# A change to a kernel

A Trainium2 kernel in raw Bass. Each change is traced through the code before it is run; then its result is given, and at the end why.

## The inputs

The reference program's inputs, by name, type and shape:

~~~text
L0_attn_a_x: float32 [8, 256, 256]
L0_attn_a_q_a_w: float32 [192, 256]
L0_attn_a_q_b_w: float32 [2048, 192]
L0_attn_a_kv_a_w: float32 [128, 256]
L0_attn_a_kv_b_w: float32 [3072, 64]
L0_attn_a_o_w: float32 [256, 2048]
L0_attn_b_wq: float32 [256, 16, 128]
L0_attn_b_wk: float32 [256, 16, 128]
L0_attn_b_wv: float32 [256, 16, 128]
L0_attn_b_wo: float32 [16, 128, 256]
L0_ffn_Wg: float32 [8, 256, 256]
L0_ffn_Wu: float32 [8, 256, 256]
L0_ffn_Wd: float32 [8, 256, 256]
L0_ffn_Wr: float32 [256, 8]
L0_ffn_temperature: float32 [1]
~~~

## The kernel

This version passes the check below. Parts that the changes do not touch are left out, as marked.

~~~python
from contextlib import ExitStack
import concourse.bass as bass
from concourse import mybir
import numpy as np
ALU = mybir.AluOpType
ACT = mybir.ActivationFunctionType
AX = mybir.AxisListType.X
F32 = mybir.dt.float32
F32R = mybir.dt.float32r
P = 128
B, T, D = 8, 256, 256
N = B * T
NT = N // P
KD = D // P
G = 512
NG = N // G
TG = G // P
# ... lines 18 to 20 left out
QR, KVR, ROT, NOPE, VD = 192, 64, 64, 64, 128
E, F = 8, 256
# ... lines 23 to 26 left out
A_PASS, A_K, A_ROT, A_V, A_O = 0, 256, 320, 576, 704
A_COLS = 1216
C_COSA, C_SINA, C_COSB, C_SINB, C_IDENT, C_MASK = 0, 256, 512, 768, 1024, 1152
# ... lines 30 to 34 left out
def norm_signals(nc, ctx, c, name):
    sem = lambda n: ctx.enter_context(nc.semaphore(f"{name}_{n}"))
    v = Core()
    v.moments, v.meanvar, v.shifted, v.rstd, v.normed = c.moments, c.meanvar, c.shifted, c.rstd, c.normed
    v.stats_done, v.var_done, v.rstd_done = sem("stats_done"), sem("var_done"), sem("rstd_done")
    v.normed_done, v.turned, v.hi_done, v.lo_done = sem("normed_done"), sem("turned"), sem("hi_done"), sem("lo_done")
    return v
def norm_stats(nc, c, v, dve, s):
    for i in range(TG):
        nc.vector.bn_stats(v.moments[:, i, :], c.x[:, s * TG + i, :]).then_inc(v.stats_done, 1)
    dve.wait_ge(v.stats_done, (2 * s + 1) * TG)
    for i in range(TG):
        nc.vector.bn_aggr(v.meanvar[:, s % 2, i, :], v.moments[:, i, :]).then_inc(v.stats_done, 1)
    dve.wait_ge(v.stats_done, (2 * s + 2) * TG)
    nc.vector.tensor_scalar(v.shifted[:, s % 2], v.meanvar[:, s % 2, :, 1], EPS, None, ALU.add).then_inc(v.var_done, 1)
# ... lines 50 to 56 left out
        ins = nc.vector.tensor_scalar(v.normed[:, i, :], c.x[:, s * TG + i, :], v.meanvar[:, s % 2, i, 0:1], v.rstd[:, s % 2, i:i + 1], ALU.subtract, ALU.mult)
# ... lines 58 to 65 left out
def norm_hi(nc, c, v, act, s, banks):
    for k in range(KD):
        act.wait_ge(v.turned, KD * s + k + 1)
        nc.scalar.copy(c.xh[:, k, s * G:(s + 1) * G], banks[k]).then_inc(v.hi_done, 1)
def norm_lo(nc, c, v, dve, s, banks):
    for k in range(KD):
        dve.wait_ge(v.hi_done, KD * s + k + 1)
        g = slice(s * G, (s + 1) * G)
        nc.vector.tensor_tensor(c.xl[:, k, g], banks[k], c.xh[:, k, g].bitcast(F32), ALU.subtract).then_inc(v.lo_done, 1)
# ... lines 75 to 79 left out
def opening(nc, c, name, a, x, const, small, temperature, order, weights, stage, stage_in):
    with ExitStack() as ctx:
        sem = lambda n: ctx.enter_context(nc.semaphore(f"{name}_{n}"))
        sb = lambda n, s, d=F32: ctx.enter_context(nc.sbuf_tensor(f"{name}_{n}", s, d))
        small_in = sb("small_in", [P, KD, S_COLS])
        swapped = sb("swapped", [P, 2, G])
        x_in = [sem(f"x_in_{s}") for s in range(NG)]
        const_in, small_read, others_in, small_hi, small_lo = sem("const_in"), sem("small_read"), sem("others_in"), sem("small_hi"), sem("small_lo")
        half_set, wr_zero = sem("half_set"), sem("wr_zero")
        q1_ready, q2_ready, keys_ready = sem("q1_ready"), sem("q2_ready"), sem("keys_ready")
# ... lines 90 to 100 stand in the diff
        def _(sp):
            tiles = lambda s: slice(s * TG, (s + 1) * TG)
            rows = x.rearrange("(t p) d -> p t d", p=P)
            sp.dma_start(c.x[:, tiles(0), :], rows[:, tiles(0), :]).then_inc(x_in[0], 16)
            sp.dma_start(c.const[:], const).then_inc(const_in, 16)
            sp.dma_start(c.x[:, tiles(1), :], rows[:, tiles(1), :]).then_inc(x_in[1], 16)
            sp.dma_start(small_in[:], small).then_inc(small_read, 16)
            for s in range(2, NG):
                sp.dma_start(c.x[:, tiles(s), :], rows[:, tiles(s), :]).then_inc(x_in[s], 16)
            sp.dma_start(c.order[:], order.to_broadcast([P, E])).then_inc(others_in, 16)
            sp.dma_start(c.temperature[:], temperature.to_broadcast([P, 1])).then_inc(others_in, 16)
            sp.dma_start(stage[:], weights[0]).then_inc(stage_in, 16)
        @block.tensor
        def _(pe):
# ... lines 115 to 118 left out
            def project(s, parts):
                pe.wait_ge(norm.lo_done, KD * (s + 1))
                if s == 0:
                    pe.wait_ge(small_lo, 1)
                for m, out, read, count, ready in ((0, Q1, q1_lo, s, q1_ready), (1, Q2, q2_lo, s, q2_ready), (2, KEYS(s), swap_done, s - 1, keys_ready))[parts]:
                    after(pe, read, count)
                    col = slice(m * P, (m + 1) * P)
                    for k in range(KD):
                        ins = matmul3(nc, out, (c.sh[:, k, col], c.sl[:, k, col]), (c.xh[:, k, slot(s)], c.xl[:, k, slot(s)]), k == 0, k == KD - 1)
# ... lines 128 to 151 stand in the diff
            def split_small():
                act.wait_ge(small_read, 16)
# ... lines 154 to 164 stand in the diff
            def keys_values(s):
# ... lines 166 to 183 stand in the diff
            def stats(s):
                dve.wait_ge(x_in[s], 16)
                norm_stats(nc, c, norm, dve, s)
            def split_small():
                dve.wait_ge(small_hi, 1)
                nc.vector.tensor_tensor(c.sl[:], small_in[:, :, 0:S_WR], c.sh[:].bitcast(F32), ALU.subtract)
                nc.vector.tensor_tensor(c.wr[:, :, E:2 * E], small_in[:, :, S_WR:S_WR + E], c.wr[:, :, 0:E].bitcast(F32), ALU.subtract).then_inc(small_lo, 1)
            def queries(s):
                dve.wait_ge(q1_hi, s + 1)
                nc.vector.tensor_tensor(a.q1l[:, slot(s)], Q1, a.q1h[:, slot(s)].bitcast(F32), ALU.subtract).then_inc(q1_lo, 1)
                dve.wait_ge(q2_hi, s + 1)
# ... lines 195 to 200 stand in the diff
            norm_rows(nc, c, norm, dve, 0)
            stats(1)
            norm_lo(nc, c, norm, dve, 0, norm_banks)
            split_small()
            norm_rows(nc, c, norm, dve, 1)
# ... lines 206 to 221 stand in the diff
        def _(pool):
            def rotate(s):
                pool.wait_ge(swap_done, s + 1)
                after(pool, keys_lo, s - 1)
                rows = swapped[64:128, s % 2, :]
                times_table(nc.gpsimd, c, rows, rows, ROT_ROWS, C_SINA).then_inc(sin_done, 1)
# ... lines 228 to 233 stand in the diff
            for s in range(NG):
                if s + 2 < NG:
                    norm_rstd(nc, c, norm, pool, s + 2)
# ... lines 237 to 242 stand in the diff
def every_fourth(keys):
    return keys.rearrange("p (t i b) -> p t b i", i=32, b=4)
def in_fours(keys):
    return keys.rearrange("p (t b i) -> p t b i", i=32, b=4)
def keys_lo_parts(engine, c, a, slot):
    return engine.tensor_tensor(in_fours(a.kl[:, slot]), every_fourth(a.keys[:, slot]), in_fours(a.kh[:, slot].bitcast(F32)), ALU.subtract)
def fold_product(nc, bank, stage, h):
    r = slice(64 * h, 64 * h + 64)
    for m in range(2):
        ins = nc.tensor.matmul(bank[:, m * KVR:(m + 1) * KVR], stage[r, A_PASS + m * P:A_PASS + (m + 1) * P], stage[r, A_K:A_K + KVR], start=True, stop=True)
    return ins
# ... lines 254 to 256 left out
def fold_upper(nc, bank, stage, wh, h):
    for upper, source in fold_parts(bank, stage, wh, h):
        ins = nc.scalar.copy(upper, source)
    return ins
def fold_lower(nc, bank, stage, wh, wl, h):
    for (upper, source), (lower, _) in zip(fold_parts(bank, stage, wh, h), fold_parts(bank, stage, wl, h)):
        ins = nc.vector.tensor_tensor(lower, source, upper.bitcast(F32), ALU.subtract)
    return ins
# ... lines 265 to 267 left out
ALL_ROWS, ROT_ROWS = slice(0, P), slice(64, P)
# ... lines 269 to 272 left out
def swap_a(nc, src, swapped):
    nc.scalar.copy(swapped[64:96], src[96:128])
    return nc.scalar.copy(swapped[96:128], src[64:96])
def swap_b(nc, src, swapped):
    nc.scalar.copy(swapped[0:64], src[64:128])
    return nc.scalar.copy(swapped[64:128], src[0:64])
def times_table(engine, c, out, src, rows, col):
    return engine.tensor_tensor(by_batch(out), by_batch(src), table(c, rows, col), ALU.mult)
def after(engine, semaphore, count):
    if not isinstance(count, int) or count > 0:
        engine.wait_ge(semaphore, count)
PAIRS = 4
# ... lines 285 to 290 stand in the diff
    with ExitStack() as ctx:
# ... lines 292 to 301 stand in the diff
        mh, ml = sb("mh", [P, 2, G], F32R), sb("ml", [P, 2, G], F32R)
# ... lines 303 to 311 stand in the diff
        out_ready, out_added = sem("out_ready"), sem("out_added")
        S = lambda j: c.ps[:, j % 2, :]
        INVERSE = c.ps[:, 2, :]
        PROJ = lambda h: c.ps[:, 3 + h, :]
        MIX = c.ps[:, 5, :]
        OUT = lambda i: c.ps[:, 7 - i, :]
        FOLD = lambda it: OUT(1) if it == 1 else INVERSE
        slot_no = lambda it, s: it * NG + s
        pair_no = lambda it, s, j: (it * NG + s) * PAIRS + j
        batch_head = lambda j: (j // 2, j % 2)
        exists = lambda n, j, by: PAIRS * n + j + by < PAIRS * SLOTS
        at = lambda n: (n // NG, n % NG)
        pair_at = lambda n, j, by: moved(*at(n), j, by)
# ... lines 325 to 331 stand in the diff
        block = ctx.enter_context(nc.Block())
        @block.sync
        def _(sp):
            def load(it):
                sp.wait_ge(wo_ready, it)
                after(sp, fold_rest, it - 1)
                sp.dma_start(stage[:], weights[it]).then_inc(stage_in, 16)
# ... lines 339 to 352 left out
        def _(pe):
            def fold_query(it, n):
                pe.wait_ge(stage_in, 16 * (it + 1))
                after(pe, spread_done, n)
                fold_product(nc, FOLD(it)[:, 0:P], stage, 0).then_inc(fold_ready, 1)
# ... lines 358 to 381 stand in the diff
                if b == 0:
                    pe.wait_ge(q_lo, 2 * slot_no(it, s) + h + 1)
                after(pe, exp_done, g - 1)
                keys = slice(s * G + b * T, s * G + (b + 1) * T)
                for q in range(2):
                    rows = slice(b * T + q * P, b * T + (q + 1) * P)
                    ins = matmul3(nc, S(j)[:, q * T:(q + 1) * T], (qh[:, s % 2, h, rows], ql[:, s % 2, h, rows]), (a.kh[:, keys], a.kl[:, keys]), True, True)
                ins.then_inc(scores_ready, 1)
            def turn_inverse(n):
# ... lines 391 to 393 left out
                if fold_after(n):
                    pe.wait_ge(fold_lo, fold_after(n))
                if s == 1 and it + 1 < HP:
                    pe.wait_ge(wo_lo, it + 2)
# ... lines 398 to 411 left out
            def output(n, i, bank=None):
                (it, s), half = at(n), n // NG % 2
                if i == 0:
                    pe.wait_ge(mix_lo, n + 1)
                    if s == 0:
                        pe.wait_ge(wo_lo, it + 1)
                if bank is None:
                    bank = OUT(i)
# ... lines 420 to 426 left out
            def step(n, j):
# ... lines 428 to 438 left out
                if j == 0 and s == 1 and it + 1 < HP:
                    pe.wait_ge(spread_done, n)
                    fold_output(it + 1, INVERSE)
                if j == 2:
                    mix(n, 0)
                    mix(n, 1)
                    turn_inverse(n)
                if n == SLOTS - 1 and j == 0:
# ... lines 447 to 457 stand in the diff
                project(2, h)
            for j in range(2, PAIRS):
                scores(0, 0, j)
            fold_query(1, 0)
# ... lines 462 to 472 left out
        def _(act):
            def fold_query(it):
                act.wait_ge(fold_ready, 2 * it)
                for h in range(2):
                    ins = fold_upper(nc, FOLD(it)[:, h * P:(h + 1) * P], stage, wh[:, it % 2], h)
                ins.then_inc(fold_hi, 1)
            def fold_output(it, bank):
                act.wait_ge(wo_ready, it + 1)
                nc.scalar.copy(woh[:, it % 2, :], bank[:, 0:D]).then_inc(wo_hi, 1)
            def swap(n, h):
                act.wait_ge(rope_read, 2 * n + h + 1)
                after(act, rotated, 0 if n == 1 else 2 * n + h - 1)
                swap_a(nc, first_bank(n, h), swapped_of(n, h)).then_inc(swap_done, 1)
            def queries_hi(n, h):
                act.wait_ge(rotated, 2 * n + h + 1)
                after(act, scores_ready, PAIRS * (n - 2) + h + 3)
                nc.scalar.copy(qh[:, n % 2, h, :], raw_of(n, h)).then_inc(q_hi, 1)
            def exps(it, s, j):
                n, (b, h) = slot_no(it, s), batch_head(j)
                act.wait_ge(maxed, pair_no(it, s, j) + 1)
                after(act, squares_done, pair_no(it, s, j) - PAIRS + 1)
                after(act, inv_done, n - 1)
                for q in range(2):
                    ins = nc.scalar.activation(probs[:, j, q, :], S(j)[:, q * T:(q + 1) * T], ACT.Exp, bias=negmax[:, j, q:q + 1], accum_out=total[:, s % 2, 2 * b + q, h:h + 1])
                ins.then_inc(exp_done, 1)
            def take_inverse(n):
                act.wait_ge(inverse_ready, n + 1)
                after(act, mixed_done, n)
                nc.scalar.copy(spread[:], INVERSE).then_inc(spread_done, 1)
            def mixed_hi(n):
                act.wait_ge(mixed_done, n + 1)
                after(act, out_ready, 2 * (n - 1))
                nc.scalar.copy(mh[:, n % 2, :], mixed[:]).then_inc(mix_hi, 1)
            def step(n, j):
# ... lines 507 to 509 left out
                if exists(n, j, LEAD):
                    exps(*pair_at(n, j, LEAD))
                if j == 0 and n >= 1:
                    mixed_hi(n - 1)
                if j < 2 and n + 3 < SLOTS:
                    swap(n + 3, j)
                if j == 1 and fold_after(n):
                    fold_query(fold_after(n))
                if j == 1 and s == 1 and it + 1 < HP:
                    fold_output(it + 1, INVERSE)
                if j >= 2 and n + 3 < SLOTS:
# ... lines 521 to 542 stand in the diff
            exps(0, 1, 1)
            for n in range(SLOTS):
                for j in range(PAIRS):
                    step(n, j)
            mixed_hi(SLOTS - 1)
# ... lines 548 to 550 left out
        def _(dve):
            def fold_query(it):
                dve.wait_ge(fold_hi, it)
                for h in range(2):
                    (upper, source), _ = fold_parts(FOLD(it)[:, h * P:(h + 1) * P], stage, wh[:, it % 2], h)
                    ins = nc.vector.tensor_tensor(wl[:, it % 2, :, h, 0:KVR], source, upper.bitcast(F32), ALU.subtract)
                ins.then_inc(fold_lo, 1)
            def fold_output(it, bank):
                dve.wait_ge(wo_hi, it + 1)
                nc.vector.tensor_tensor(wol[:, it % 2, :], bank[:, 0:D], woh[:, it % 2, :].bitcast(F32), ALU.subtract).then_inc(wo_lo, 1)
            def rope(n, h):
                m = 2 * n + h
                dve.wait_ge(proj_ready, m + 1)
                after(dve, q_lo, 0 if n < 2 else h + 1 if n == 2 else m - 1)
                times_table(nc.vector, c, raw_of(n, h), first_bank(n, h), ALL_ROWS, C_COSA).then_inc(rope_read, 1)
            def sines(n, h):
# ... lines 567 to 575 stand in the diff
            def turn_squares(it, s, j):
                n = slot_no(it, s)
                dve.wait_ge(exp_done, pair_no(it, s, j) + 1)
                after(dve, landed[n % 2], LANDED * (n // 2))
                nc.vector.transpose(out=squares[n % 2][:, :, :, j, :], in_=probs[:, j].rearrange("p q (k b i) -> p b (q k) i", k=2, b=4)).then_inc(squares_done, 1)
# ... lines 581 to 589 left out
            def add_out(n, i, bank=None):
                dve.wait_ge(out_ready, 2 * n + i + 1)
                t = n % NG * TG + 2 * i
                nc.vector.tensor_tensor(c.x[:, t:t + 2, :], (OUT(i) if bank is None else bank).rearrange("p (t d) -> p t d", d=D), c.x[:, t:t + 2, :], ALU.add).then_inc(out_added, 1)
# ... lines 594 to 596 left out
            def step(n, j):
# ... lines 598 to 609 left out
                if j < 2 and n + 3 < SLOTS:
                    rope(n + 3, j)
                if j == 2 and n + 3 < SLOTS:
                    sines(n + 3, 1)
# ... lines 614 to 616 left out
                    invert(n + 1)
                if last and s >= 2 and j == 2:
                    normalise_stats(s - 2)
                if last and s >= 2 and j == 3:
# ... lines 621 to 646 stand in the diff
            turn_squares(0, 0, 2)
            turn_squares(0, 0, 3)
            invert(0)
            row_max(0, 1, 1)
            dve.wait_ge(q_lo, 4)
            turn_squares(0, 1, 0)
# ... lines 653 to 666 left out
        def _(pool):
            def rotate(n, h):
                rows, other = raw_of(n, h)[64:128], swapped_of(n, h)[64:128]
                if n < 3:
                    pool.wait_ge(sin_done, 2 * n + h + 1)
                elif h == 1:
                    pool.wait_ge(sin_done, n + 4)
                else:
                    pool.wait_ge(swap_done, 2 * n + h + 1)
                    times_table(nc.gpsimd, c, other, other, ROT_ROWS, C_SINA).then_inc(side_done, 1)
                    pool.wait_ge(side_done, n - 2)
                pool.wait_ge(rope_read, 2 * n + h + 1)
                nc.gpsimd.tensor_tensor(rows, rows, other, ALU.add).then_inc(rotated, 1)
                pool.wait_ge(rotated, 2 * n + h + 1)
            def queries_lo(n, h):
                pool.wait_ge(q_hi, 2 * n + h + 1)
                if n == 1 and h == 0:
                    pool.wait_ge(q_lo, 2)
                nc.gpsimd.tensor_tensor(ql[:, n % 2, h, :], raw_of(n, h), qh[:, n % 2, h, :].bitcast(F32), ALU.subtract).then_inc(q_lo, 1)
                pool.wait_ge(q_lo, 2 * n + h + 1)
            def widen(n):
                pool.wait_ge(inv_done, n + 1)
                after(pool, inverse_ready, n)
                nc.gpsimd.tensor_copy(wide[:], inv[:].unsqueeze(3).to_broadcast([P, TG, 2, KVR])).then_inc(wide_done, 1)
                pool.wait_ge(wide_done, n + 1)
            def mixed_lo(n):
                pool.wait_ge(mix_hi, n + 1)
                nc.gpsimd.tensor_tensor(ml[:, n % 2, :], mixed[:], mh[:, n % 2, :].bitcast(F32), ALU.subtract).then_inc(mix_lo, 1)
                pool.wait_ge(mix_lo, n + 1)
            def fold_rest_parts(it):
                pool.wait_ge(fold_hi, it)
# ... lines 698 to 706 stand in the diff
                rotate(2, h)
            for h in range(2):
                queries_lo(2, h)
            fold_rest_parts(1)
# ... lines 711 to 732 left out
def first_weights_b(nc, b):
    def upper(act):
        act.wait_ge(b.stage_in, 16)
        for part in PARTS_B:
            nc.scalar.copy(flat_b(b.wh[:, 0, part]), flat_b(b.stage[:, part])).then_inc(b.w_hi, 1)
        act.wait_ge(b.wo_in, 16)
        nc.scalar.copy(b.woh[:, 0], b.wo_stage[:]).then_inc(b.wo_hi, 1)
    def lower(dve):
        for i, part in enumerate(PARTS_B):
            dve.wait_ge(b.w_hi, i + 1)
            nc.vector.tensor_tensor(flat_b(b.wl[:, 0, part]), flat_b(b.stage[:, part]), flat_b(b.wh[:, 0, part]).bitcast(F32), ALU.subtract).then_inc(b.w_lo, 1)
        dve.wait_ge(b.wo_hi, 1)
        nc.vector.tensor_tensor(b.wol[:, 0], b.wo_stage[:], b.woh[:, 0].bitcast(F32), ALU.subtract).then_inc(b.wo_lo, 1)
    return upper, lower
def first_projections_b(nc, c, b, pe, norm):
    pe.wait_ge(b.w_lo, 1)
    pe.wait_ge(norm.lo_done, KD)
    for i, bank in enumerate(first_banks_b(c)):
# ... lines 751 to 753 left out
        ins.then_inc(b.proj_ready, 1)
def attention_b(nc, c, name, b, w_qkv, w_out, stage, wo_stage, stage_in, wo_in, own_norm, norm, ahead):
    W, SQ, LEAD = T + P, 32, 7
    LANDED = 4 * 16
    with ExitStack() as ctx:
        sem = lambda n: ctx.enter_context(nc.semaphore(f"{name}_{n}"))
        sb = lambda n, s, d=F32: ctx.enter_context(nc.sbuf_tensor(f"{name}_{n}", s, d))
        wh, wl, woh, wol = b.wh, b.wl, b.woh, b.wol
        qk = sb("qk", [P, 2, 4, G])
        swapped = sb("swapped", [P, 2, G])
        values = sb("values", [P, 2, TG, 2 * P])
# ... lines 765 to 769 left out
        w_hi, w_lo, wo_hi, wo_lo, proj_ready = b.w_hi, b.w_lo, b.wo_hi, b.wo_lo, b.proj_ready
        rope_read, rotated, values_done = sem("rope_read"), sem("rotated"), sem("values_done")
        scores_ready, maxed, exp_done, inv_done = sem("scores_ready"), sem("maxed"), sem("exp_done"), sem("inv_done")
        squares_done, landed = sem("squares_done"), [sem("landed_even"), sem("landed_odd")]
        pv_done, mix_hi, mix_lo = sem("pv_done"), sem("mix_hi"), sem("mix_lo")
        vproj_ready, out_ready, half_added, out_added = sem("vproj_ready"), sem("out_ready"), sem("half_added"), sem("out_added")
        swap_done, sin_done = sem("swap_done"), sem("sin_done")
        S = lambda j: c.ps[:, j % 2, :]
        PROJ = lambda i: c.ps[:, 3 + i % 2, :]
        VALUES = c.ps[:, 2, :]
        FIRST = first_banks_b(c)
        MIX = lambda h: c.ps[:, 5 + h, :]
        OUT = c.ps[:, 7, :]
# ... lines 783 to 813 left out
        def _(pe):
            def project(it, half, s, i):
                n = slot_no(it, s)
                if i == 0 and s == 0:
                    pe.wait_ge(w_lo, 2 * it + 1)
                pe.wait_ge(rope_read, 4 * n + i - 1)
                pe.wait_ge(swap_done, 4 * n + i - 1)
                col = slice((i // 2) * P, (i // 2) * P + P)
                g = slice(s * G, (s + 1) * G)
                for k in range(KD):
                    ins = matmul3(nc, PROJ(i), (wh[:, half, i % 2, k, col], wl[:, half, i % 2, k, col]), (c.xh[:, k, g], c.xl[:, k, g]), k == 0, k == KD - 1)
                ins.then_inc(proj_ready, 1)
# ... lines 826 to 930 left out
        def _(act):
# ... lines 932 to 942 left out
            def swap(it, s, i):
                m = 4 * slot_no(it, s) + i
                act.wait_ge(rope_read, m + 1)
                after(act, rotated, m - 1)
                swap_b(nc, PROJ(i), swapped[:, i % 2, :]).then_inc(swap_done, 1)
            def exps(it, s, j):
                g = pair_no(it, s, j)
                act.wait_ge(maxed, g + 1)
                for q in range(2):
                    ins = nc.scalar.activation(probs[:, j, span[q]], probs[:, j, span[q]], ACT.Exp, scale=-1.0, bias=negmax[:, j, q:q + 1], accum_out=total[:, j, q:q + 1])
                ins.then_inc(exp_done, 1)
# ... lines 954 to 1017 left out
        def _(dve):
# ... lines 1019 to 1024 left out
            def rope(it, s, i):
                m = 4 * slot_no(it, s) + i
                dve.wait_ge(proj_ready, m + 1)
                times_table(nc.vector, c, qk[:, s % 2, i, :], PROJ(i), ALL_ROWS, C_COSB).then_inc(rope_read, 1)
            def first_rope(i):
                dve.wait_ge(proj_ready, i + 1)
                times_table(nc.vector, c, qk[:, 0, i, :], FIRST[i], ALL_ROWS, C_COSB).then_inc(rope_read, 1)
                after(dve, rotated, i - 1)
                times_table(nc.vector, c, swapped[0:64, i % 2, :], FIRST[i][64:128], slice(64, 128), C_SINB)
                times_table(nc.vector, c, swapped[64:128, i % 2, :], FIRST[i][0:64], slice(0, 64), C_SINB).then_inc(swap_done, 1)
            def row_max(it, s, j):
                dve.wait_ge(scores_ready, pair_no(it, s, j) + 1)
                for q in range(2):
                    mask = c.const[:, C_MASK + (1 - q) * P:C_MASK + 2 * P]
                    ins = nc.vector.tensor_tensor_reduce(out=probs[:, j, span[q]], in0=S(j)[:, span[q]], in1=mask, scale=-1.0, scalar=3e38, op0=ALU.add, op1=ALU.min, accum_out=negmax[:, j, q:q + 1])
                ins.then_inc(maxed, 1)
# ... lines 1041 to 1043 left out
            def turn_squares(it, s, j):
                after(dve, landed[s % 2], LANDED * (2 * it + s // 2))
                nc.vector.transpose(out=squares[:, s % 2, :, :, j, :], in_=probs[:, j].rearrange("p (k i b) -> p b k i", k=3, b=4)).then_inc(squares_done, 1)
# ... lines 1047 to 1145 left out
        def _(pool):
# ... lines 1147 to 1152 left out
            def rotate(n):
                for i in range(4):
                    m = 4 * n + i
                    pool.wait_ge(swap_done, m + 1)
                    rows, other = qk[:, n % 2, i, :], swapped[:, i % 2, :]
                    times_table(nc.gpsimd, c, other, other, ALL_ROWS, C_SINB).then_inc(sin_done, 1)
                    pool.wait_ge(sin_done, m - 3)
                    pool.wait_ge(rope_read, m + 1)
                    nc.gpsimd.tensor_tensor(rows, rows, other, ALU.add).then_inc(rotated, 1)
# ... lines 1162 to 1165 left out
def experts(nc, c, name, weights, stage, stage_in, own_norm, ahead=(), norm=None, result=None, b=None):
    with ExitStack() as ctx:
        sem = lambda n: ctx.enter_context(nc.semaphore(f"{name}_{n}"))
        sb = lambda n, s, d=F32: ctx.enter_context(nc.sbuf_tensor(f"{name}_{n}", s, d))
# ... lines 1170 to 1177 left out
        wh, wl = sb("wh", [P, 2, 3, KD, F], F32R), sb("wl", [P, 2, 3, KD, F], F32R)
# ... lines 1179 to 1186 left out
        OUT = lambda i: c.ps[:, 4 + i, :].rearrange("p (t d) -> p t d", d=D)
# ... lines 1188 to 1454 left out
def hybrid_kernel(nc, x, const, order, small, temperature, wa, wb_qkv, wb_out, wf, out):
    with ExitStack() as ctx:
        sb = lambda n, s, d=F32: ctx.enter_context(nc.sbuf_tensor(n, s, d))
# ... lines 1458 to 1461 left out
        c.ident = c.const[:, C_IDENT:C_IDENT + P]
# ... lines 1463 to 1473 left out
        a_in, b_in, bo_in = (ctx.enter_context(nc.semaphore(n)) for n in ("a_weights_in", "b_weights_in", "b_output_weights_in"))
        f1_in, f2_in = ([ctx.enter_context(nc.semaphore(f"{f}_weights_in_{e}")) for e in ("even", "odd")] for f in ("f1", "f2"))
        stored = [ctx.enter_context(nc.semaphore(f"stored_{s}")) for s in range(NG)]
        c.moments, c.meanvar = sb("moments", [P, TG, 6]), sb("meanvar", [P, 2, TG, 2])
        c.shifted, c.rstd = sb("shifted", [P, 2, TG]), sb("rstd", [P, 2, TG])
        c.normed = sb("normed", [P, TG, D])
        norm2, norm3, norm4 = (norm_signals(nc, ctx, c, n) for n in ("norm2", "norm3", "norm4"))
        c.ps = ctx.enter_context(nc.psum_tensor("ps", [P, 8, 512], F32))
        with ExitStack() as inner:
            sa = lambda n, s, d=F32: inner.enter_context(nc.sbuf_tensor(n, s, d))
            a = Core()
            a.q1h, a.q1l, a.q2 = sa("q1h", [P, N], F32R), sa("q1l", [P, N], F32R), sa("q2", [P, N], F32R)
# ... lines 1486 to 1491 stand in the diff
        with ExitStack() as inner:
            sb, sem = lambda n, s, d=F32: inner.enter_context(nc.sbuf_tensor(n, s, d)), lambda n: inner.enter_context(nc.semaphore(f"ab_{n}"))
            b = Core()
            b.wh, b.wl = sb("b_wh", [P, 2, 3, KD, 2 * P], F32R), sb("b_wl", [P, 2, 3, KD, 2 * P], F32R)
            b.woh, b.wol = sb("b_woh", [P, 2, 2, D], F32R), sb("b_wol", [P, 2, 2, D], F32R)
            b.w_hi, b.w_lo, b.wo_hi, b.wo_lo, b.proj_ready = sem("w_hi"), sem("w_lo"), sem("wo_hi"), sem("wo_lo"), sem("proj_ready")
            b.stage, b.wo_stage, b.stage_in, b.wo_in = b_stage, bo_stage, b_in, bo_in
# ... lines 1499 to 1511 left out
    half = 64
# ... lines 1513 to 1563 left out
~~~

## The check

Each version is built for the chip and then run in the instruction-level simulator with its race detector on. The run must end, and the outputs must be finite and agree with the reference within bounds. A version can fail by a data race, a semaphore race, a deadlock, NaN or inf, wrong values, a read of memory that it has not written, or a refusal by the build. The simulator fills memory that was never written with NaN and refuses most reads of bytes that still belong to an earlier tile.

## Change 1, to the kernel above

~~~diff
--- before.py
+++ after.py
@@ -90,11 +90,13 @@
         q1_hi, q1_lo, q2_hi, q2_lo = sem("q1_hi"), sem("q1_lo"), sem("q2_hi"), sem("q2_lo")
         rope_read, swap_done, sin_done, rotated = sem("rope_read"), sem("swap_done"), sem("sin_done"), sem("rotated")
         keys_hi, keys_lo, turned, values_done = sem("keys_hi"), sem("keys_lo"), sem("turned"), sem("values_done")
-        fold_ready, fold_hi = sem("fold_ready"), sem("fold_hi")
+        fold_ready, fold_hi, fold_lo = sem("fold_ready"), sem("fold_hi"), sem("fold_lo")
         norm, norm_banks = norm_signals(nc, ctx, c, "norm1"), [c.ps[:, 0, :], c.ps[:, 1, :]]
         Q1, Q2 = c.ps[:, 2, :], c.ps[:, 3, :]
         KEYS = lambda s: c.ps[:, 4 + s % 2, :]
-        TURNED = lambda s: c.ps[:, 6 + s % 2, 0:TG * KVR]
+        TURNED = c.ps[:, 6, 0:TG * KVR]
+        SPARE = c.ps[:, 7, :]
+        FIRST = lambda h: c.ps[:, 3 - h, :]
         slot = lambda s: slice(s * G, (s + 1) * G)
         block = ctx.enter_context(nc.Block())
         @block.sync
@@ -128,24 +130,41 @@
                     ins.then_inc(ready, 1)
             def turn_keys(s):
                 pe.wait_ge(rope_read, s + 1)
-                after(pe, values_done, s - 1)
+                after(pe, values_done, s)
                 for i in range(TG):
                     t = s * TG + i
-                    ins = nc.tensor.transpose(TURNED(s)[:, i * KVR:(i + 1) * KVR], a.keys[0:KVR, t * P:(t + 1) * P], c.ident[0:KVR, 0:KVR])
+                    ins = nc.tensor.transpose(TURNED[:, i * KVR:(i + 1) * KVR], a.keys[0:KVR, t * P:(t + 1) * P], c.ident[0:KVR, 0:KVR])
                 ins.then_inc(turned, 1)
+            def fold():
+                pe.wait_ge(stage_in, 16)
+                fold_product(nc, SPARE[:, 0:P], stage, 0).then_inc(fold_ready, 1)
+                pe.wait_ge(fold_ready, 1)
+                fold_product(nc, SPARE[:, P:2 * P], stage, 1)
+                fold_output_product(nc, SPARE[:, 2 * P:], stage).then_inc(a.wo_ready, 1)
+            def first_queries(h):
+                pe.wait_ge(fold_lo, 1)
+                pe.wait_ge(a.wo_lo, 1)
+                pe.wait_ge(q2_lo, 1)
+                after(pe, a.rope_read, h)
+                after(pe, a.swap_done, h)
+                project_a(nc, a, 0, 0, h, SPARE).then_inc(a.proj_ready, 1)
+            def second_queries(h):
+                pe.wait_ge(q2_lo, NG)
+                project_a(nc, a, 0, 1, h, FIRST(h)).then_inc(a.proj_ready, 1)
             turn_rows(0)
             project(0, slice(0, 2))
             turn_rows(1)
             project(0, slice(2, 3))
+            fold()
             for s in range(1, NG):
                 if s + 1 < NG:
                     turn_rows(s + 1)
                 project(s, slice(0, 3))
                 turn_keys(s - 1)
-            pe.wait_ge(stage_in, 16)
-            pe.wait_ge(q2_lo, NG)
-            for h, bank in ((0, Q1), (1, Q2)):
-                fold_product(nc, bank, stage, h).then_inc(fold_ready, 1)
+                if s < NG - 1:
+                    first_queries(s - 1)
+            for h in range(2):
+                second_queries(h)
             turn_keys(NG - 1)
         @block.scalar
         def _(act):
@@ -154,11 +173,25 @@
                 act.wait_ge(wr_zero, 1)
                 nc.scalar.copy(c.sh[:], small_in[:, :, 0:S_WR])
                 nc.scalar.copy(c.wr[:, :, 0:E], small_in[:, :, S_WR:S_WR + E]).then_inc(small_hi, 1)
+            def fold():
+                act.wait_ge(a.wo_ready, 1)
+                for h in range(2):
+                    ins = fold_upper(nc, SPARE[:, h * P:(h + 1) * P], stage, a.wh[:, 0], h)
+                ins.then_inc(fold_hi, 1)
+                nc.scalar.copy(a.woh[:, 0, :], SPARE[:, 2 * P:]).then_inc(a.wo_hi, 1)
+            def first_swap(h):
+                act.wait_ge(a.rope_read, h + 1)
+                swap_a(nc, SPARE, a.swapped[:, h, :]).then_inc(a.swap_done, 1)
+            def first_hi(h):
+                act.wait_ge(a.rotated, h + 1)
+                nc.scalar.copy(a.qh[:, 0, h, :], a.raw[:, h, :]).then_inc(a.q_hi, 1)
             def queries(s):
                 act.wait_ge(q1_ready, s + 1)
                 nc.scalar.copy(a.q1h[:, slot(s)], Q1).then_inc(q1_hi, 1)
                 act.wait_ge(q2_ready, s + 1)
                 nc.scalar.copy(a.q2[:, slot(s)], Q2).then_inc(q2_hi, 1)
+                if s == 0:
+                    fold()
                 act.wait_ge(rope_read, s + 1)
                 after(act, rotated, s - 1)
                 swap_a(nc, KEYS(s), swapped[:, s % 2, :]).then_inc(swap_done, 1)
@@ -166,18 +199,21 @@
                 act.wait_ge(rotated, s + 1)
                 nc.scalar.copy(in_fours(a.kh[:, slot(s)]), every_fourth(a.keys[:, slot(s)])).then_inc(keys_hi, 1)
                 act.wait_ge(turned, s + 1)
-                nc.scalar.copy(a.values[:, s * TG:(s + 1) * TG, :], TURNED(s).rearrange("p (t d) -> p t d", d=KVR)).then_inc(values_done, 1)
+                nc.scalar.copy(a.values[:, s * TG:(s + 1) * TG, :], TURNED.rearrange("p (t d) -> p t d", d=KVR)).then_inc(values_done, 1)
             norm_hi(nc, c, norm, act, 0, norm_banks)
             split_small()
             for s in range(NG):
+                if s == 2:
+                    first_swap(0)
                 if s + 1 < NG:
                     norm_hi(nc, c, norm, act, s + 1, norm_banks)
                 queries(s)
                 if s >= 1:
                     keys_values(s - 1)
-            for h, bank in ((0, Q1), (1, Q2)):
-                act.wait_ge(fold_ready, h + 1)
-                fold_upper(nc, bank, stage, a.wh[:, 0], h).then_inc(fold_hi, 1)
+                if s == 2:
+                    first_swap(1)
+            first_hi(0)
+            first_hi(1)
             keys_values(NG - 1)
         @block.vector
         def _(dve):
@@ -195,6 +231,23 @@
                 nc.vector.tensor_tensor(a.q2[64:128, slot(s)], Q2[64:128], a.q2[64:128, slot(s)].bitcast(F32), ALU.subtract).then_inc(q2_lo, 1)
                 dve.wait_ge(keys_ready, s + 1)
                 times_table(nc.vector, c, a.keys[:, slot(s)], KEYS(s), ALL_ROWS, C_COSA).then_inc(rope_read, 1)
+            def fold():
+                dve.wait_ge(fold_hi, 1)
+                for h in range(2):
+                    ins = fold_lower(nc, SPARE[:, h * P:(h + 1) * P], stage, a.wh[:, 0], a.wl[:, 0], h)
+                ins.then_inc(fold_lo, 1)
+                dve.wait_ge(a.wo_hi, 1)
+                nc.vector.tensor_tensor(a.wol[:, 0, :], SPARE[:, 2 * P:], a.woh[:, 0, :].bitcast(F32), ALU.subtract).then_inc(a.wo_lo, 1)
+            def first_rope(h):
+                dve.wait_ge(a.proj_ready, h + 1)
+                times_table(nc.vector, c, a.raw[:, h, :], SPARE, ALL_ROWS, C_COSA).then_inc(a.rope_read, 1)
+            def first_sines(h):
+                dve.wait_ge(a.swap_done, h + 1)
+                rows = a.swapped[64:128, h, :]
+                times_table(nc.vector, c, rows, rows, ROT_ROWS, C_SINA).then_inc(a.sin_done, 1)
+            def first_lo(h):
+                dve.wait_ge(a.q_hi, h + 1)
+                nc.vector.tensor_tensor(a.ql[:, 0, h, :], a.raw[:, h, :], a.qh[:, 0, h, :].bitcast(F32), ALU.subtract).then_inc(a.q_lo, 1)
             nc.vector.memset(c.minus_half[:], -0.5).then_inc(half_set, 1)
             nc.vector.memset(c.wr[:].bitcast(F32), 0.0).then_inc(wr_zero, 1)
             stats(0)
@@ -206,16 +259,24 @@
             for s in range(NG):
                 if s + 2 < NG:
                     stats(s + 2)
+                if s == 2:
+                    first_rope(0)
                 if s + 1 < NG:
                     norm_lo(nc, c, norm, dve, s + 1, norm_banks)
                 if s + 2 < NG:
                     norm_rows(nc, c, norm, dve, s + 2)
                 queries(s)
+                if s == 0:
+                    fold()
+                if s == 2:
+                    first_sines(0)
+                    first_rope(1)
+                if s == 3:
+                    first_sines(1)
             dve.wait_ge(others_in, 32)
             nc.vector.reciprocal(c.inv_temperature[:], c.temperature[:])
-            for h, bank in ((0, Q1), (1, Q2)):
-                dve.wait_ge(fold_hi, h + 1)
-                fold_lower(nc, bank, stage, a.wh[:, 0], a.wl[:, 0], h)
+            first_lo(0)
+            first_lo(1)
             dve.wait_ge(keys_hi, NG)
             keys_lo_parts(nc.vector, c, a, slot(NG - 1))
         @block.gpsimd
@@ -228,6 +289,10 @@
                 pool.wait_ge(sin_done, s + 1)
                 pool.wait_ge(rope_read, s + 1)
                 nc.gpsimd.tensor_tensor(a.keys[64:128, slot(s)], a.keys[64:128, slot(s)], swapped[64:128, s % 2, :], ALU.add).then_inc(rotated, 1)
+            def first_rotate(h):
+                pool.wait_ge(a.sin_done, h + 1)
+                pool.wait_ge(a.rope_read, h + 1)
+                nc.gpsimd.tensor_tensor(a.raw[64:128, h, :], a.raw[64:128, h, :], a.swapped[64:128, h, :], ALU.add).then_inc(a.rotated, 1)
             pool.wait_ge(half_set, 1)
             norm_rstd(nc, c, norm, pool, 0)
             norm_rstd(nc, c, norm, pool, 1)
@@ -237,6 +302,9 @@
                     pool.wait_ge(norm.rstd_done, s + 3)
                 rotate(s)
                 pool.wait_ge(rotated, s + 1)
+                if s == NG - 1:
+                    for h in range(2):
+                        first_rotate(h)
                 if s >= 1:
                     pool.wait_ge(keys_hi, s)
                     keys_lo_parts(nc.gpsimd, c, a, slot(s - 1)).then_inc(keys_lo, 1)
@@ -285,6 +353,17 @@
 def moved(it, s, j, by):
     at = PAIRS * s + j + by
     return it + at // (PAIRS * NG), at // PAIRS % NG, at % PAIRS
+def project_a(nc, a, half, s, h, out):
+    g = slice(s * G, (s + 1) * G)
+    nc.tensor.matmul(out, a.wl[:, half, 0, h, :], a.q1h[:, g], start=True, stop=False)
+    nc.tensor.matmul(out, a.wh[:, half, 0, h, :], a.q1l[:, g], start=False, stop=False)
+    nc.tensor.matmul(out, a.wl[:, half, 1, h, :], a.q2[:, g], start=False, stop=False)
+    nc.tensor.matmul(out, a.wh[:, half, 1, h, :], a.q2[:, g], start=False, stop=False)
+    return nc.tensor.matmul(out, a.wh[:, half, 0, h, :], a.q1h[:, g], start=False, stop=True)
+def fold_output_product(nc, bank, stage):
+    for h in range(2):
+        ins = nc.tensor.matmul(bank[64 * h:64 * h + 64, 0:D], stage[:, A_V + h * KVR:A_V + (h + 1) * KVR], stage[:, A_O + h * D:A_O + (h + 1) * D], start=True, stop=True)
+    return ins
 def attention_a(nc, c, name, a, weights, stage, stage_in, norm, ahead):
     SQ, LEAD, SLOTS = 32, 6, HP * NG
     LANDED = 4 * 16
@@ -292,10 +371,7 @@
         sem = lambda n: ctx.enter_context(nc.semaphore(f"{name}_{n}"))
         sb = lambda n, s, d=F32: ctx.enter_context(nc.sbuf_tensor(f"{name}_{n}", s, d))
         wh, wl = a.wh, a.wl
-        woh, wol = sb("woh", [P, 2, D], F32R), sb("wol", [P, 2, D], F32R)
-        raw = sb("raw", [P, 2, G])
-        qh, ql = sb("qh", [P, 2, 2, G], F32R), sb("ql", [P, 2, 2, G], F32R)
-        swapped = sb("swapped", [P, 2, G])
+        woh, wol, raw, qh, ql, swapped = a.woh, a.wol, a.raw, a.qh, a.ql, a.swapped
         negmax, total, inv = sb("negmax", [P, PAIRS, 2]), sb("total", [P, 2, TG, 2]), sb("inv", [P, TG, 2])
         probs = sb("probs", [P, PAIRS, 2, T])
         wide, spread, mixed = sb("wide", [P, TG, 2, KVR]), sb("spread", [P, G]), sb("mixed", [P, G])
@@ -303,9 +379,9 @@
         squares = [m.rearrange("p (b g j i) -> p b g j i", b=4, g=4, j=PAIRS) for m in a.squares]
         probsT = [m.rearrange("p (a g j i) -> p a g j i", a=4, g=4, j=PAIRS) for m in (sb("probsT", [P, 2 * PAIRS * T])[:], a.probsT)]
         fold_ready, fold_hi, fold_lo, fold_rest = sem("fold_ready"), sem("fold_hi"), sem("fold_lo"), sem("fold_rest")
-        wo_ready, wo_hi, wo_lo = sem("wo_ready"), sem("wo_hi"), sem("wo_lo")
-        proj_ready, rope_read, swap_done, sin_done, side_done = sem("proj_ready"), sem("rope_read"), sem("swap_done"), sem("sin_done"), sem("side_done")
-        rotated, q_hi, q_lo = sem("rotated"), sem("q_hi"), sem("q_lo")
+        wo_ready, wo_hi, wo_lo = a.wo_ready, a.wo_hi, a.wo_lo
+        proj_ready, rope_read, swap_done, sin_done, side_done = a.proj_ready, a.rope_read, a.swap_done, a.sin_done, sem("side_done")
+        rotated, q_hi, q_lo = a.rotated, a.q_hi, a.q_lo
         scores_ready, maxed, exp_done, inv_done, wide_done, mixed_done = sem("scores_ready"), sem("maxed"), sem("exp_done"), sem("inv_done"), sem("wide_done"), sem("mixed_done")
         squares_done, landed = sem("squares_done"), [sem("landed_even"), sem("landed_odd")]
         inverse_ready, spread_done, pv_done, mix_hi, mix_lo = sem("inverse_ready"), sem("spread_done"), sem("pv_done"), sem("mix_hi"), sem("mix_lo")
@@ -325,7 +401,7 @@
         def fold_after(n):
             it, s = at(n)
             return it + 2 if s == NG - 1 and it + 2 < HP else None
-        first_bank = lambda n, h: c.ps[:, (3 + h, 5 - 3 * h)[n], :] if n < 2 else PROJ(h)
+        first_bank = lambda n, h: c.ps[:, 3 - h, :] if n == 1 else PROJ(h)
         raw_of = lambda n, h: a.keys[:, h * G:(h + 1) * G] if n == 1 else raw[:, h, :]
         swapped_of = lambda n, h: a.keys[:, (2 + h) * G:(3 + h) * G] if n == 1 else swapped[:, h, :]
         norm_banks = [PROJ(0), PROJ(1)]
@@ -358,24 +434,16 @@
                 pe.wait_ge(fold_ready, 2 * it - 1)
                 fold_product(nc, FOLD(it)[:, P:2 * P], stage, 1).then_inc(fold_ready, 1)
             def fold_output(it, bank):
-                for h in range(2):
-                    ins = nc.tensor.matmul(bank[64 * h:64 * h + 64, 0:D], stage[:, A_V + h * KVR:A_V + (h + 1) * KVR], stage[:, A_O + h * D:A_O + (h + 1) * D], start=True, stop=True)
-                ins.then_inc(wo_ready, 1)
+                fold_output_product(nc, bank, stage).then_inc(wo_ready, 1)
             def project(n, h):
                 (it, s), half = at(n), n // NG % 2
                 if s == 0:
                     after(pe, fold_lo, it)
                     after(pe, fold_rest, it)
-                free = 0 if n < 2 else h + 1 if n == 2 else 2 * n + h - 1
+                free = 3 - 3 * h if n == 2 else 2 * n + h - 1
                 after(pe, rope_read, free)
                 after(pe, swap_done, free)
-                g = slice(s * G, (s + 1) * G)
-                out = first_bank(n, h)
-                nc.tensor.matmul(out, wl[:, half, 0, h, :], a.q1h[:, g], start=True, stop=False)
-                nc.tensor.matmul(out, wh[:, half, 0, h, :], a.q1l[:, g], start=False, stop=False)
-                nc.tensor.matmul(out, wl[:, half, 1, h, :], a.q2[:, g], start=False, stop=False)
-                nc.tensor.matmul(out, wh[:, half, 1, h, :], a.q2[:, g], start=False, stop=False)
-                nc.tensor.matmul(out, wh[:, half, 0, h, :], a.q1h[:, g], start=False, stop=True).then_inc(proj_ready, 1)
+                project_a(nc, a, half, s, h, PROJ(h)).then_inc(proj_ready, 1)
             def scores(it, s, j):
                 g = pair_no(it, s, j)
                 b, h = batch_head(j)
@@ -447,11 +515,6 @@
                     pe.wait_ge(rope_read, 2 * SLOTS)
                     pe.wait_ge(swap_done, 2 * SLOTS)
                     norm_turn(nc, c, norm, pe, 0, norm_banks)
-            pe.wait_ge(stage_in, 16)
-            fold_output(0, OUT(0))
-            for n in range(2):
-                for h in range(2):
-                    project(n, h)
             for j in range(2):
                 scores(0, 0, j)
             for h in range(2):
@@ -521,22 +584,17 @@
                     queries_hi(n + 3, j - 2)
                 if n == SLOTS - 1 and j == 0:
                     norm_hi(nc, c, norm, act, 0, norm_banks)
-            fold_output(0, OUT(0))
-            swap(0, 0)
-            swap(0, 1)
             swap(1, 0)
-            queries_hi(0, 0)
+            exps(0, 0, 0)
             swap(1, 1)
-            queries_hi(0, 1)
+            exps(0, 0, 1)
             queries_hi(1, 0)
-            exps(0, 0, 0)
+            swap(2, 0)
+            exps(0, 0, 2)
             queries_hi(1, 1)
-            exps(0, 0, 1)
-            swap(2, 0)
             swap(2, 1)
-            exps(0, 0, 2)
+            exps(0, 0, 3)
             queries_hi(2, 0)
-            exps(0, 0, 3)
             queries_hi(2, 1)
             fold_query(1)
             exps(0, 1, 0)
@@ -567,9 +625,6 @@
                 dve.wait_ge(swap_done, 2 * n + h + 1)
                 rows = swapped_of(n, h)[64:128]
                 times_table(nc.vector, c, rows, rows, ROT_ROWS, C_SINA).then_inc(sin_done, 1)
-            def queries_lo(n, h):
-                dve.wait_ge(q_hi, 2 * n + h + 1)
-                nc.vector.tensor_tensor(ql[:, n % 2, h, :], raw[:, h, :], qh[:, n % 2, h, :].bitcast(F32), ALU.subtract).then_inc(q_lo, 1)
             def row_max(it, s, j):
                 dve.wait_ge(scores_ready, pair_no(it, s, j) + 1)
                 nc.vector.tensor_reduce(negmax[:, j, :], S(j).rearrange("p (q t) -> p q t", q=2), AX, ALU.max, negate=True).then_inc(maxed, 1)
@@ -621,26 +676,19 @@
                     norm_rows(nc, c, norm, dve, s - 2)
                 if last and s == 3 and j == 1:
                     norm_lo(nc, c, norm, dve, 0, norm_banks)
-            fold_output(0, OUT(0))
-            rope(0, 0)
-            rope(0, 1)
             rope(1, 0)
-            sines(0, 0)
+            row_max(0, 0, 0)
             rope(1, 1)
-            sines(0, 1)
+            row_max(0, 0, 1)
             sines(1, 0)
-            queries_lo(0, 0)
+            rope(2, 0)
+            row_max(0, 0, 2)
             sines(1, 1)
-            queries_lo(0, 1)
-            row_max(0, 0, 0)
-            row_max(0, 0, 1)
-            rope(2, 0)
             rope(2, 1)
-            row_max(0, 0, 2)
+            row_max(0, 0, 3)
             sines(2, 0)
-            row_max(0, 0, 3)
+            turn_squares(0, 0, 0)
             sines(2, 1)
-            turn_squares(0, 0, 0)
             turn_squares(0, 0, 1)
             fold_query(1)
             row_max(0, 1, 0)
@@ -698,9 +746,8 @@
                 rot = stage[:, A_ROT:A_ROT + 4 * ROT].rearrange("p (m h d) -> p m h d", m=2, h=2)
                 nc.gpsimd.tensor_tensor(wl[:, it % 2, :, :, KVR:P], rot, wh[:, it % 2, :, :, KVR:P].bitcast(F32), ALU.subtract).then_inc(fold_rest, 1)
                 pool.wait_ge(fold_rest, it)
-            for n in range(2):
-                for h in range(2):
-                    rotate(n, h)
+            for h in range(2):
+                rotate(1, h)
             for h in range(2):
                 queries_lo(1, h)
             for h in range(2):
@@ -1486,6 +1533,12 @@
             a.keys, a.kh, a.kl = sa("keys", [P, N]), sa("kh", [P, N], F32R), sa("kl", [P, N], F32R)
             a.wh, a.wl = sa("a_wh", [P, 2, 2, 2, P], F32R), sa("a_wl", [P, 2, 2, 2, P], F32R)
             a.values = sa("values", [P, NT, KVR])
+            a.woh, a.wol = sa("a_woh", [P, 2, D], F32R), sa("a_wol", [P, 2, D], F32R)
+            a.raw, a.swapped = sa("a_raw", [P, 2, G]), sa("a_swapped", [P, 2, G])
+            a.qh, a.ql = sa("a_qh", [P, 2, 2, G], F32R), sa("a_ql", [P, 2, 2, G], F32R)
+            sem = lambda n: inner.enter_context(nc.semaphore(f"aa_{n}"))
+            a.wo_ready, a.wo_hi, a.wo_lo, a.proj_ready, a.rope_read = sem("wo_ready"), sem("wo_hi"), sem("wo_lo"), sem("proj_ready"), sem("rope_read")
+            a.swap_done, a.sin_done, a.rotated, a.q_hi, a.q_lo = sem("swap_done"), sem("sin_done"), sem("rotated"), sem("q_hi"), sem("q_lo")
             a.squares, a.probsT = [f_stages[:, 0:2 * PAIRS * T], a.keys[:]], b_stages[:]
             opening(nc, c, "open", a, x, const, small, temperature, order, wa, a_stage, a_in)
             attention_a(nc, c, "aa", a, wa, a_stage, a_in, norm2, [(f_stage[:, e], wf[e], f1_in[e]) for e in range(2)])
~~~

### Trace

1. The diff, hunk by hunk.
- opening names: adds `fold_lo`; `TURNED` becomes bank 6 only; `SPARE` is bank 7; `FIRST(h)` is bank 3-h.
- opening PE: `turn_keys` waits one step tighter; adds `fold`, `first_queries`, `second_queries`; drops the fold into Q1/Q2.
- opening ACT: adds `fold`, `first_swap`, `first_hi`.
- opening DVE: adds `fold`, `first_rope`, `first_sines`, `first_lo`.
- opening Pool: adds `first_rotate`.
- helpers: `project_a`, `fold_output_product`.
- attention_a: buffers and semaphores come from `a`; `first_bank`, `free` and the PE, ACT, DVE and Pool prologues change.
- hybrid_kernel: allocates `a.woh` to `a.ql` and ten `aa_` semaphores.

2. `TURNED`: does a transpose overwrite unread values? `turn_keys(s)` now waits `values_done >= s`, so for s=3 it waits 3, which ACT raises at `keys_values(2)` in trip s=3. For s=0 there is no wait and bank 6 is unused. The single bank is covered.

3. Opening, PE against ACT and DVE, trip s=0: can `fold` block? PE has issued `project(0, slice(2, 3))`, then waits only `stage_in` 16, the last load on SP. ACT reaches `fold` after the Q2 copy and waits `a.wo_ready` 1. DVE reaches its own after `queries(0)`, whose `keys_ready` 1 came before PE's fold. No cycle arises here.

4. Trips s=1 and s=2. `first_queries(0)` waits `fold_lo` 1, `wo_lo` 1 and `q2_lo` 1; DVE gives all of them in trip 0, and `q1_lo` precedes `q2_lo` on DVE. In trip 2 DVE does `first_rope(0)` (proj_ready 1) and ACT does `first_swap(0)` (rope_read 1) before `norm_hi(3)`, which `norm_lo(3)` needs. PE `first_queries(1)` waits rope_read 1 and swap_done 1, so bank 7 is free. DVE then does `first_sines(0)` and `first_rope(1)`; ACT's `first_swap(1)` follows `keys_values(1)`, whose `turned` 2 precedes `first_queries(1)`. These progress.

5. Trip s=3 and the tail. DVE `first_sines(1)` raises sin_done to 2; Pool's `first_rotate(0)` and `(1)` wait 1 and 2, then raise rotated to 2; `first_hi` and `first_lo` follow. `first_lo` reads raw rows 64:128 written by Pool; ACT's rotated wait ahead of `q_hi` carries that order. `second_queries(0)` writes bank 3 and `(1)` bank 2 after `q2_lo` 4, and DVE's earlier read of Q1 precedes that. proj_ready ends at 4.

6. Attention prologue. `project(2,0)` writes bank 3 with free = 3: `rope(1,0)` and `swap(1,0)` are the third counts. `project(2,1)` writes bank 4 with free = 0; bank 4 was last KEYS(2), read in the previous block. DVE order `rope(1,0)`, `row_max` 0, `rope(1,1)`, `row_max` 1, `sines(1,0)` meets ACT's `swap(1,0)`, `exps` 0, `swap(1,1)`, `exps` 1, `queries_hi(1,0)` without a cycle. Pool's `rotate(1,0)` waits sin_done 3, given by `sines(1,0)`. `swap(2,0)` waits rotated 3 and rope_read 5; DVE issues `rope(2,0)` right after `sines(1,0)`. `queries_hi(2,0)` waits scores_ready 3, and the head-0 scores are pairs 0 and 2, so `qh[:, 0, 0]` is free. Counts agree.

7. First writes under the new names. `a.wh`, `a.wl`: `fold_upper` and `fold_lower` for h=0,1. `a.woh`, `a.wol`: the opening folds. `raw`, `swapped`: `first_rope` and `first_swap`; only rows 64:128 of `swapped` are read. `qh`, `ql` slot 0: `first_hi`, `first_lo`. Every read in `scores(0, 0, j)` has a writer. The space is moved: about 28 KiB joins opening, which lacks attention's `probs`, `probsT`, `wide`, `mh` and `ml`.

8. PE writes into bank 7. `fold_product` h=0 uses stage rows 0:64 and h=1 rows 64:128, which are different row tiles. `pe.wait_ge(fold_ready, 1)` stands between them. After h=1, `fold_output_product` follows with no wait, on all 128 rows, into columns 256:512 of the same bank. Can it run beside the h=1 product? The Trainium skill's PSUM page forbids two different row tiles writing one bank at once; the full-height tile includes rows 64:128, so the two cannot be wholly disjoint. The skill does not say more about this pair, so it stays a minor doubt.

9. ACT and DVE readers of bank 7 in the folds. ACT: `ins.then_inc(fold_hi, 1)` and then, with no wait, `nc.scalar.copy(a.woh[:, 0, :], SPARE[:, 2 * P:]).then_inc(a.wo_hi, 1)`, which reads bank 7 columns 256:512 on all partitions. DVE: `dve.wait_ge(fold_hi, 1)` and then `fold_lower` on `SPARE[:, h * P:(h + 1) * P]`, which reads bank 7 columns 0:256. Does anything order the woh copy with those reads? `fold_hi` is raised before the copy, and `a.wo_hi` is awaited only after both `fold_lower` calls. Nothing on DVE waits for the copy first, and ACT does not wait for `fold_lo`.

10. Does that overlap matter, since both sides only read? The Trainium skill's PSUM page states that ScalarE-read with VectorE-read on one bank and quadrant raises `PSUM_COLLISION`, disjoint columns included. The code's own habits agree: `swap_a` writes only `swapped`, yet `first_swap` waits `a.rope_read` so that ACT reads the bank after DVE. The replaced folds gave each head its own bank (Q1, Q2) and handed that bank from ACT to DVE. Timing favours overlap: stage is the last load, so DVE is likely parked at `fold_hi` when it rises, just as ACT starts the woh copy.

11. Other readers of bank 7: `first_rope` and `first_swap` are ordered by `a.rope_read`; PE's next write waits `fold_lo` and `wo_lo`. Those close.

12. Weighing. Semaphore counts, first writes and progress hold on the printed lines. The one pair without an order is ACT's woh copy against DVE's `fold_lower` on bank 7, a PSUM bank conflict in the first fold, met before any later value is formed. The remaining doubt is whether the detector counts two reads as a conflict. The forecast is a bank conflict.

Verdict before the run: it fails with a data race (chance of passing: 36 in 100).

### Result

The version failed with a data race.

~~~text
PsumBankConflict: PSUM bank conflict (core 0): DVE READ(ps) and the earlier Activation READ(ps) both use PSUM bank 7, partitions 0-31, and nothing orders them: the earlier instruction is Activation instruction #13 and engine DVE is only synchronized with Activation instructions through #12.
Prior Instruction I-274 : ACT TensorCopy out=[dt.float32r@a_woh_set:[[512, 128], [1, 256]]] in=[dt.float32@ps_set+3840:[[4096, 128], [1, 256]]]  update:S[aa_wo_hi]++1
Current Instruction I-410 : DVE TensorTensor wait:S[open_fold_hi]>=1 out=[dt.float32r@a_wl_set:[[1024, 128], [256, 2], [1, 64]]] in=[dt.float32@ps_set+3584:[[4096, 128], [1, 128]], dt.float32@a_wh_set:[[1024, 128], [256, 2], [1, 64]]] op=AluOpType.subtract 
~~~

## Trying a fix

Step 9 found this fault: Activation instruction #13 is the `a.woh` copy that raises `aa_wo_hi`, while DVE's first `fold_lower` subtraction waits only `open_fold_hi`, which covers Activation through #12. Both read bank 7; DVE's `a.wo_hi` wait must precede `fold_lower`.

~~~diff
--- before.py
+++ after.py
@@ -234,8 +234,8 @@
             def fold():
                 dve.wait_ge(fold_hi, 1)
+                dve.wait_ge(a.wo_hi, 1)
                 for h in range(2):
                     ins = fold_lower(nc, SPARE[:, h * P:(h + 1) * P], stage, a.wh[:, 0], a.wl[:, 0], h)
                 ins.then_inc(fold_lo, 1)
-                dve.wait_ge(a.wo_hi, 1)
                 nc.vector.tensor_tensor(a.wol[:, 0, :], SPARE[:, 2 * P:], a.woh[:, 0, :].bitcast(F32), ALU.subtract).then_inc(a.wo_lo, 1)
             def first_rope(h):
~~~

With `a.wo_hi` awaited first, every DVE read of `SPARE` in the fold follows ACT's last read of it there. ACT raises that count without waiting for DVE, so no cycle forms, and no count or buffer changes. Later bank 7 readers are already ordered by `a.rope_read` and `a.swap_done`. The remaining risk is a second fault in the reordered attention prologue, which the first run did not reach; its printed waits agree. Chance of passing: 83 in 100.

The patched version failed with a data race.

~~~text
RaceCondition: Serialization hazard (Pool instruction with Q7 core 0 reading SBUF partitions 64-79 then Pool instruction with Q7 core 4 reading SBUF partitions 64-79): the earlier instruction is Pool instruction #21 and engine Pool is only synchronized with Pool instructions through #19 when the current instruction issues; two Q7 cores both reading, or both writing, the same 16 SBUF partitions at the same time can corrupt data and hang the Pool engine (seen on trn2 hardware). Make the Pool engine wait for the earlier instruction's completion before it issues the current one.
Earlier instruction:
I-524 :  PL TensorTensor wait:S[aa_rope_read]>=2 out=[dt.float32@a_raw_set+66048:[[1024, 64], [1, 512]]] in=[dt.float32@a_raw_set+66048:[[1024, 64], [1, 512]], dt.float32@a_swapped_set+66048:[[1024, 64], [1, 512]]] op=AluOpType.add  update:S[aa_rotated]++1
Current instruction:
[cut]
~~~

### A second try, on top of the first

The bank 7 conflict is no longer reported; a fault it hid now shows. Pool #21 is I-524, the `first_rotate(1)` add: operands start at partition 64, so Q7 core 0 serves 64-79. The current instruction is cut. In program order `keys_lo_parts(nc.gpsimd, c, a, slot(s - 1))` follows in trip 3; it starts at partition 0, so core 4 serves 64-79. Its waits, `rotated` 4 and `keys_hi` 3, cover neither `first_rotate`: Pool is synchronized through #19, just before them. The change's `first_rotate` call at `s == NG - 1` set this off by separating that wait from `keys_lo_parts`. Pool must await `a.rotated` after these adds. The wait belongs in `first_rotate`, as attention's `rotate` awaits its own add.

~~~diff
--- before.py
+++ after.py
@@ -294,4 +294,5 @@
                 pool.wait_ge(a.rope_read, h + 1)
                 nc.gpsimd.tensor_tensor(a.raw[64:128, h, :], a.raw[64:128, h, :], a.swapped[64:128, h, :], ALU.add).then_inc(a.rotated, 1)
+                pool.wait_ge(a.rotated, h + 1)
             pool.wait_ge(half_set, 1)
             norm_rstd(nc, c, norm, pool, 0)
~~~

Each `first_rotate` now ends with its own completion, so `keys_lo_parts` starts after both adds. Only Pool raises `a.rotated`, to 1 and then 2, and each wait follows its own increment, so no count changes and no cycle arises. In attention the printed `rotate`, `queries_lo` and `fold_rest_parts` already wait after their own work. A third fault in the unexecuted prologue is the main remaining risk. Chance of passing: 83 in 100.

The patched version passed the check.

The run confirms both orders, DVE's bank 7 reads after ACT's and `keys_lo_parts` after both `first_rotate` adds; it was not made on a chip. This cures both faults and gives up only overlaps. `first_rotate(0)`'s own wait exceeds the need, since both adds start at partition 64 and keep the same cores; the wait for 2 suffices. Try 1's forecast put the remaining risk in attention's prologue; the second fault lay in `opening`.

## Why change 1 failed

Two rules decide the case. The first is in the message and on the Trainium skill's PSUM page: two engines may not use one bank × quadrant at once, two reads and disjoint columns included. Before the change, the head products stood in Q1 and Q2, handed over per head by `fold_hi`; the output product used `OUT(0)`, and its DVE read waited for `wo_hi`.

The second is in the Pool message: two Q7 cores may not both read, or both write, the same 16 partitions at once. Cores are counted from the operand's start partition, so an instruction on rows 64:128 and a full-height one need a wait between them. Before the change, `pool.wait_ge(rotated, s + 1)` gave it.

A chip would be harmed whenever the bank reads overlap: the page measured `PSUM_COLLISION`, with colliding readers mostly getting wrong data. The Pool message says that its hazard was seen on trn2 hardware. This kernel's overlap on a chip is not run.

The trace in hindsight. The forecast was right about the first fault. Step 9 decided it, and step 10 supplied the read-against-read rule.

Step 3 is false where PE's `fold` "waits only `stage_in` 16": it also has `pe.wait_ge(fold_ready, 1)`, raised by its own first product, so the absence of a cycle stands.

The first result settles step 12's doubt: the detector does count two reads as a conflict. The later run refutes step 12's claim that this was the one pair without an order. Step 5 follows `first_rotate(0)` and `(1)` to their consumers, but does not weigh the full-height `keys_lo_parts` that Pool issues next.

Step 8's doubt about PE products of different row height in bank 7 is not settled for a chip; the patched version keeps those lines. Step 10's "DVE is likely parked at `fold_hi`" is a timing guess, which the finding did not need.

To carry over. When a change packs several products into one PSUM bank, check that a wait orders every two accesses by different engines to one quadrant of that bank, reads and other columns included. A semaphore raised before an engine's later access does not cover that access. When it inserts a Pool instruction with another start partition, check that a wait stands between it and each Pool instruction that reaches the same partitions through other Q7 cores.
